# A change to a kernel

A Trainium2 kernel in raw Bass. Each change is traced through the code before it is run; then its result is given, and at the end why.

## The inputs

From the reference program:

~~~python
kernel_name = 'mk_xattn_ffn_d2_seqx_r8_c159d5'
~~~

The reference program's inputs, by name, type and shape:

~~~text
x: float32 [32, 64, 512]
ctx_4096: float32 [32, 64, 512]
mask_BxSxS2_ff1: float32 [32, 64, 64]
mask_1x1xSxS2_ff0: float32 [1, 1, 64, 64]
L0_xattn_wq: float32 [512, 4096]
L0_xattn_wk: float32 [512, 1024]
L0_xattn_wv: float32 [512, 1024]
L0_xattn_wo: float32 [4096, 512]
L0_ffn_qweight_gu: uint32 [64, 2752]
L0_ffn_qzeros_gu: uint32 [4, 344]
L0_ffn_scales_gu: float32 [4, 2752]
L0_ffn_g_idx_gu: int32 [512]
L0_ffn_qweight_down: uint32 [172, 512]
L0_ffn_qzeros_down: uint32 [10, 64]
L0_ffn_scales_down: float32 [10, 512]
L0_ffn_g_idx_down: int32 [1376]
L1_xattn_q_proj_w: float32 [4096, 512]
L1_xattn_k_proj_w: float32 [1024, 512]
L1_xattn_v_proj_w: float32 [1024, 512]
L1_xattn_o_proj_w: float32 [512, 4096]
L1_xattn_q_norm_w: float32 [128]
L1_xattn_k_norm_w: float32 [128]
L1_ffn_Wq: float32 [64, 512]
L1_ffn_Wr: float32 [48, 64]
L1_ffn_aux_keys: float32 [128, 64]
L1_ffn_aux_values: float32 [128, 512]
L1_ffn_Wvd: float32 [32, 512]
L1_ffn_Wvu: float32 [512, 32]
L1_ffn_Wu1: float32 [128, 512]
L1_ffn_bu1: float32 [128]
L1_ffn_Wu2: float32 [1, 128]
L1_ffn_bu2: float32 [1]
L1_ffn_gate_w1: float32 []
L1_ffn_gate_bias: float32 []
L1_ffn_log_rel: float32 [128]
~~~

## The kernel

This version passes the check below. Parts that the changes do not touch are left out, as marked.

~~~python
from contextlib import ExitStack
import numpy as np
import concourse.bass as bass
from concourse import mybir
F32 = mybir.dt.float32
F16 = mybir.dt.float16
BF16 = mybir.dt.bfloat16
U32 = mybir.dt.uint32
I32 = mybir.dt.int32
U8 = mybir.dt.uint8
ALU = mybir.AluOpType
ACTF = mybir.ActivationFunctionType
AX = mybir.AxisListType.X
NB, SQ, D = 32, 64, 512
T = NB * SQ
NH, NKV, DH = 32, 8, 128
KT = D // 128
TC = 512
NC = T // TC
BC = TC // SQ
INTER = 1376
# ... lines 22 to 27 left out
THREE = ((0, 0), (0, 1), (1, 0))
UNITS = [
    [(g, c) for c in range(NC) for g in range(2)] + [(g, c) for g in range(2, NKV) for c in range(NC)],
    [(g, c) for c in range(NC) for g in range(2)] + [(g, c) for g in range(2, NKV - 2) for c in range(NC)]
    + [(g, c) for c in range(NC) for g in (NKV - 2, NKV - 1)],
]
NU = len(UNITS[0])
# ... lines 35 to 38 left out
        self.handle, self.count, self.value = handle, 0, {}
    def of(self, key=None, n=1):
        self.count += n
        self.value[key] = self.count
        return self.handle
# ... lines 44 to 51 left out
        self.do, self.real, self.passed = do, real, {}
    def wait_ge(self, signal, key):
        self.wait_count(signal, signal.value[key] if self.real else 0)
    def wait_count(self, signal, n):
        if n > self.passed.get(signal, 0):
            self.passed[signal] = n
            if self.real:
                self.do.wait_ge(signal.handle, n)
def build(nc, din, out):
    ctx = ExitStack()
    with ctx:
# ... lines 63 to 65 left out
        def signal(name):
            s = Signal(ctx.enter_context(nc.semaphore("s_" + name)))
            every.append(s)
            return s
        X = sb("X", [128, T // 128, D], F32)
        CTB = sb("CTB", [128, 4096 * NC], F16)
        XTB = sb("XTB", [128, 4096 * NC], F16)
# ... lines 73 to 76 left out
        CST = sb("CST", [128, 260], F32)
        SHC = sb("SHC", [128, 1], U32)
        SML = sb("SML", [128, 704], F32)
        ONEB = sb("ONEB", [128, 2], BF16)
        IDB = sb("IDB", [128, 128], BF16)
        JUNK = sb("JUNK", [128, 2048], BF16)
        PSP = sb("PSP", [128, 2, 2, TC], F16)
        PB = [ctx.enter_context(nc.psum_tensor(f"PB{i}", [128, 512], F32)) for i in range(8)]
# ... lines 85 to 87 left out
        CT, XT = parts(CTB), parts(XTB)
        IDN = CST[:, 0:128]
# ... lines 90 to 97 left out
        def words(a, n, dt=F32):
            v = AR[:, a:a + n]
            return v if dt == F32 else v.bitcast(dt)
        QT = [words(1024 * n, 1024, F16) for n in range(2)]
        KTT_all = words(2048, 512, F16)
        KTT = [KTT_all[:, 512 * n:512 * n + 512] for n in range(2)]
        V = [[words(2560 + 512 * b + 256 * n, 256, F16).rearrange("p (t d) -> p t d", t=4) for n in range(2)]
             for b in range(2)]
        KF, KR = words(3584, 512), words(4096, 512)
        M1 = [words(a, 512) for a in (4608, 5120, 11776, 12288)]
        RT_all = words(5632, 1024)
        RT = [RT_all[:, 0:512], RT_all[:, 512:1024], words(12800, 512), words(13312, 512)]
        SS = words(6656, 1024).rearrange("p (a n) -> p a n", a=2)
        PT_all = words(7680, 1024, F16).rearrange("p (a q b n) -> p a q b n", a=2, q=2, b=4)
        PT = [PT_all[:, :, n, :, :] for n in range(2)]
        AT = [words(8704 + 1024 * n, 1024, F16).rearrange("p (h t) -> p h t", h=4) for n in range(2)]
        MK = words(10752, 1024)
# ... lines 115 to 125 stand in the diff
        def by_batch(t):
            return t.rearrange("p (b s) -> p b s", s=SQ)
# ... lines 128 to 134 left out
        def wset_of(L, g):
            return WSET[(g + L) % 2]
# ... lines 137 to 184 left out
        MXT, SMT, RCT, RSQ, HLF = sm(16), sm(16), sm(16), sm(16), sm(16)
        KSS, RSK, PWN = sm(4), sm(4), sm(4)
# ... lines 187 to 202 left out
        def eco(L, g, n):
            i = (L * NKV + g) * 2 + n
            return ECO[:, i:i + 1]
        cst_in, sh_in, mask1_in, tail_in, out_done = [signal(n) for n in ("cst_in", "sh_in", "mask1_in", "tail_in", "out_done")]
# ... lines 207 to 214 stand in the diff
                                 "at_hi", "xt_hi")]
        k_sq, q_sq, tab_hi, uq_hi, silu_ok, h_hi, t_act, x_out, squared = \
            [signal(n) for n in ("k_sq", "q_sq", "tab_hi", "uq_hi", "silu_ok", "h_hi", "t_act", "x_out", "squared")]
# ... lines 218 to 232 stand in the diff
        def w(L, g, kind):
            return ("w", L, g, kind)
# ... lines 235 to 248 left out
        STAGED = {key: areas[0] for key, areas in LOADS if areas}
# ... lines 250 to 260 stand in the diff
        def plan_prep(L, u, key, a=0, peak=3, scale=5, low=(7, 8)):
# ... lines 262 to 266 left out
        def plan_ln(L, u, i, c, early=True):
# ... lines 268 to 285 left out
        for slot, c in ((4, 1), (6, 2), (7, 3)):
# ... lines 287 to 298 left out
        for (u, slot), stage in zip(((26, 9), (27, 4), (27, 6), (27, 7), (27, 9)), range(5)):
            plan(0, u, slot, "sc", 1, stage)
        for (u, slot), stage in zip(((27, 8), (28, 4), (28, 4), (28, 5), (28, 5)), range(5)):
# ... lines 302 to 307 left out
        for k, u, slot, hi in ((0, 29, 2, 3), (1, 29, 7, 5), (2, 30, 1, 7), (3, 30, 7, 0)):
# ... lines 309 to 314 left out
        for half in range(2):
# ... lines 316 to 372 left out
        for slot, stage in enumerate((("l1_setup", 0), ("peak", ("l1",), 4), ("scale", ("l1",)), ("l1_setup", 1))):
# ... lines 374 to 407 left out
        before = {x: LN_TILES[n - 2] for n, x in enumerate(LN_TILES) if n > 1}
# ... lines 409 to 447 left out
        def sync(sp):
# ... lines 449 to 453 left out
            def gather(kind):
# ... lines 455 to 457 left out
                sp.wait_ge(v_mm, (0, u, 0))
# ... lines 459 to 462 left out
                if kind == 0:
                    sp.wait_ge(wo_mm, (0, u, 3))
                    sp.wait_ge(tab, ("zp", 0))
                    for g in range(4):
# ... lines 467 to 481 stand in the diff
                    for sig, k in spent(held[a]) if a in held else ():
# ... lines 483 to 564 left out
                        sp.do.dma_start(dst, src).then_inc(tail_in.of("tail", 16), 16)
# ... lines 566 to 575 stand in the diff
                sp.wait_ge(*((x_out, (c, t)) if (c, t) in BY_PE else (fin, (c, t))))
                sp.do.dma_start(ov[:, 4 * c + t, :], X[:, 4 * c + t, :]).then_inc(out_done.of("out", 16), 16)
            sp.wait_ge(out_done, "out")
        def tensor(pe):
            emptied = [()] * 8
            def bank(i, *after):
                for sig, key in emptied[i]:
                    pe.wait_ge(sig, key)
                emptied[i] = after
                return PB[i]
            def weights(L, g, kind):
                key = w(L, g, kind)
                pe.wait_ge(w_hi, (key, 3))
                pe.wait_ge(lo_of(key), (key, 3))
# ... lines 590 to 616 left out
            def keys_values(u, half):
# ... lines 618 to 622 left out
                for t2 in range(2):
                    tok = slice((2 * half + t2) * 128, (2 * half + t2 + 1) * 128)
                    n = 0
                    for k in range(KT):
                        for x, y in THREE:
                            m = pe.do.matmul(b[:, t2 * 256:(t2 + 1) * 256], CT[x][c][:, k, tok], wkv[y][:, k, :],
# ... lines 629 to 655 stand in the diff
                    bk = bank(4 + pair, (s_sub if by_pe else s_out, (L, u, pair)))
                    if by_pe:
# ... lines 658 to 669 stand in the diff
                for pair in range(2):
                    bk = bank(4 + pair, (pt_hi, (L, u, pair)), (pt_lo, (L, u, pair)))
                    pe.wait_ge(p_n, (L, u, pair))
                    for b2 in range(4):
                        m = pe.do.transpose(bk[:, b2 * 128:(b2 + 1) * 128], SS[:, pair, b2 * 128:(b2 + 1) * 128], IDN)
                    m.then_inc(pt_mm.of((L, u, pair)), 1)
            def output(L, u, t):
# ... lines 677 to 679 left out
                for odd in range(2):
                    pe.wait_ge(at_hi, (L, u, t // 2, odd))
                    pe.wait_ge(at_lo, (L, u, t // 2, odd))
                b = bank(WB_OUT[t], (x_add, (L, u, t)))
                n = 0
                for h in range(4):
                    for x, y in THREE:
                        m = pe.do.matmul(b[:, :], AT[x][:, h, t * 128:(t + 1) * 128], wo[y][:, h, :],
# ... lines 688 to 710 stand in the diff
                    bk = [bank(PVB[j][odd], (at_hi, (L, u, j, odd)), (at_lo, (L, u, j, odd))) for odd in range(2)]
                    for pair in range(2):
                        if by_dma(L, u):
                            pe.wait_ge(pt_in, (L, u))
# ... lines 715 to 924 left out
            def side(*where):
                for name, *a in SIDE.get(where, ()):
                    if name in STAGE:
                        STAGE[name](*a)
            def front(L, u, beside):
                if L == 0:
# ... lines 931 to 943 stand in the diff
                    front(L, u + 1, u)
                    if not by_dma(L, u):
                        turn_p(L, u)
# ... lines 947 to 956 stand in the diff
            def turn_over():
                u = NU - 1
# ... lines 959 to 1050 left out
            ln_turn(0, 0, 0)
            peak(w(0, 1, 1), 4)
# ... lines 1053 to 1063 stand in the diff
            turn_over()
            for i, (s, c) in enumerate(FFN):
# ... lines 1066 to 1071 left out
                side("f", s, c, 2)
                if s < 5:
# ... lines 1074 to 1089 stand in the diff
        def scalar(act):
            copy = ACTF.Copy
            def squares(key):
# ... lines 1093 to 1096 left out
                if squared.count:
                    act.wait_count(squared, squared.count)
# ... lines 1099 to 1162 left out
            def queries_0(u, h):
                act.wait_ge(q_add, (u, h))
                if u > 0:
                    act.wait_ge(s_mm, (0, u - 1, 1))
                act.do.activation(head_of(QT[0], h), by_batch(M1[h]), copy).then_inc(q_hi.of((0, u, h)), 1)
            def values_1(u, half):
# ... lines 1169 to 1174 left out
                if u > 0:
                    act.wait_ge(k_mul, u - 1)
                for t2 in range(2):
                    t = 2 * half + t2
                    if k_sq.count:
                        act.wait_count(k_sq, k_sq.count)
                    if u == 0 and t == 0:
                        act.wait_ge(w_lop, (w(1, 0, 2), 3))
                    act.do.activation(KSC, src[:, t2, 0:128], ACTF.Square, accum_out=KSS[:, t:t + 1]
# ... lines 1184 to 1212 stand in the diff
                    if L == 0:
                        act.wait_ge(co_ok, (0, u, 1))
                        act.do.activation(SS[:, pair, :], SS[:, pair, :], ACTF.Exp, scale=co(0, u, 1)
                                          ).then_inc(exp_ok.of((0, u, pair)), 1)
                    else:
                        act.do.activation(SS[:, pair, :], SS[:, pair, :], ACTF.Exp).then_inc(exp_ok.of((1, u, pair)), 1)
            def halved_p(L, u):
                for pair in range(2):
                    act.wait_ge(p_n, (L, u, pair))
                    if (L, u) != (0, 1):
                        act.wait_ge(pt_in, unit_before(L, u))
                    act.do.activation(PH[:, pair, :], SS[:, pair, :], copy).then_inc(ph.of((L, u, pair)), 1)
# ... lines 1225 to 1401 left out
            def side(*where):
                for name, *a in SIDE.get(where, ()):
                    if name in STAGE:
                        STAGE[name](*a)
            def front(L, u, beside):
                if L == 0:
# ... lines 1408 to 1414 left out
                    for h in range(4):
# ... lines 1416 to 1418 left out
                        if h == 1 and by_dma(0, beside):
                            halved_p(0, beside)
# ... lines 1421 to 1445 stand in the diff
                        weighed(L, u - 1)
                    front(L, u + 1, u)
                    if not by_dma(L, u):
# ... lines 1449 to 1456 stand in the diff
                u = NU - 1
# ... lines 1458 to 1558 left out
            for s, c in FFN[2:]:
# ... lines 1560 to 1564 left out
                if s < 5:
# ... lines 1566 to 1577 stand in the diff
            last_tail()
        def vector(dve):
            def small(o, a, s1, s2, op0, op1, sig=dv, key=None):
                dve.wait_count(dv, dv.count)
# ... lines 1582 to 1655 left out
            def unit_scale(L, u):
                g, c = UNITS[L][u]
                dve.wait_ge(scale_ok, ("c", c))
                if L == 0:
                    small(co(L, u, 1), power(("c", c)), eco(L, g, 0), CO_MIN, ALU.mult, ALU.max, co_ok, (L, u, 1))
                else:
                    small(co(L, u, 1), inverse(("c", c)), eco(L, g, 1), inverse(("c", c)), ALU.mult, ALU.mult, co_ok, (L, u, 1))
# ... lines 1663 to 1679 left out
            def keys_0(u):
                dve.wait_ge(kt_hi, (0, u))
                dve.do.tensor_tensor(KTT[1], KF, KTT[0], ALU.subtract).then_inc(kt_lo.of((0, u)), 1)
            def queries_0(u, h):
                dve.wait_ge(q_hi, (0, u, h))
                dve.do.tensor_tensor(head_of(QT[1], h), by_batch(M1[h]), head_of(QT[0], h), ALU.subtract
                                     ).then_inc(q_lo.of((0, u, h)), 1)
            def values_1(u, half):
                src = PB[2 + half][:, :].rearrange("p (t n) -> p t n", t=2)
                tsl = slice(2 * half, 2 * half + 2)
# ... lines 1690 to 1700 stand in the diff
                dve.do.tensor_tensor(V[u % 2][1][:, tsl, :], src[:, :, 128:256], V[u % 2][0][:, tsl, :], ALU.subtract
                                     ).then_inc(v_lo.of((1, u, half)), 1)
# ... lines 1703 to 1721 stand in the diff
                    dve.wait_ge(pl, (L, u, pair))
                else:
                    dve.wait_ge(pt_mm, (L, u, pair))
            def soft_max_0(u):
# ... lines 1726 to 1729 left out
                found = []
# ... lines 1731 to 1747 left out
                for pair in range(2):
                    dve.wait_count(dv, found[pair])
# ... lines 1750 to 1754 left out
            def soft_max_1(u):
                v = [by_batch(SS[:, pair, :]) for pair in range(2)]
# ... lines 1757 to 1777 stand in the diff
                    dve.wait_count(dv, found[pair])
                    dve.do.tensor_tensor(v[pair], v[pair], mx[pair].unsqueeze(2).to_broadcast([128, BC, SQ]), ALU.subtract
                                         ).then_inc(s_sub.of((1, u, pair)), 1)
            def soft_sum(L, u):
                summed = []
                for pair in range(2):
                    cols = slice(pair * BC, (pair + 1) * BC)
                    dve.wait_ge(exp_ok, (L, u, pair))
                    dve.do.tensor_reduce(SMT[:, cols], by_batch(SS[:, pair, :]), AX, ALU.add).then_inc(dv.of(), 1)
                    summed.append(dv.count)
                for pair in range(2):
                    cols = slice(pair * BC, (pair + 1) * BC)
                    dve.wait_count(dv, summed[pair])
                    if L or u:
                        dve.wait_ge(p_n, (L, u - 1, pair) if u else (0, NU - 1, pair))
                    dve.do.reciprocal(RCT[:, cols], SMT[:, cols]).then_inc(rcp.of((L, u, pair)), 1)
# ... lines 1794 to 2067 left out
            def r_lg():
                dve.wait_ge(t_mm, ("lg", 3))
                dve.do.tensor_scalar(LGT[:, 12:16], PB[TB_LG[3]][:, 0:4], BU2, -80.0, ALU.add, ALU.max).then_inc(t_dve.of(("lg", 3)), 1)
# ... lines 2071 to 2074 left out
            def side(*where):
                for name, *a in SIDE.get(where, ()):
# ... lines 2077 to 2084 stand in the diff
                    soft_sum(0, beside)
                    if u > 1:
# ... lines 2087 to 2089 left out
                    for h in range(4):
                        turned_q(u, h)
                        if h in (2, 3):
                            queries_0(u, h - 2)
                        side(0, beside, 1 + h)
# ... lines 2095 to 2108 stand in the diff
                        weighed(L, u - 1)
# ... lines 2110 to 2119 stand in the diff
                        queries_0(u + 1, 2)
                    if not by_dma(L, u):
                        turned_p(L, u)
# ... lines 2123 to 2132 stand in the diff
                    side(L, u, 9)
            def turn_over():
# ... lines 2135 to 2267 left out
            for i, (s, c) in enumerate(FFN):
# ... lines 2269 to 2276 left out
                    hidden(s, c, 1)
# ... lines 2278 to 2291 stand in the diff
        def gpsimd(pool):
# ... lines 2293 to 2322 left out
            def queries_0(u, h):
                pool.wait_ge(q_sin, (u, h))
                pool.wait_ge(q_cos, (u, h))
                pool.do.tensor_tensor(M1[h], M1[h], RT[h], ALU.add).then_inc(q_add.of((u, h)), 1)
            def soft_norm(L, u):
                for pair in range(2):
                    v, cols = by_batch(SS[:, pair, :]), slice(pair * BC, (pair + 1) * BC)
                    pool.wait_ge(rcp, (L, u, pair))
                    pool.do.tensor_tensor(v, v, RCT[:, cols].unsqueeze(2).to_broadcast([128, BC, SQ]), ALU.mult
                                          ).then_inc(p_n.of((L, u, pair)), 1)
            def halved_p(L, u, pair):
                pool.wait_ge(ph, (L, u, pair))
                if (L, u) != (0, 1):
                    pool.wait_ge(pt_in, unit_before(L, u))
# ... lines 2337 to 2343 stand in the diff
                kf = KF.rearrange("p (t d) -> p t d", t=4)
                pool.wait_ge(ones_ok, "half")
                pool.wait_ge(k_ms, u)
                pool.do.tensor_tensor(RSK[:, :], KSS[:, :], HLF[:, 0:4], ALU.pow).then_inc(k_pow.of(u), 1)
# ... lines 2348 to 2364 stand in the diff
                pool.wait_ge(uq_hi, (s, k))
                pool.do.tensor_tensor(GUW[pl][1][:, k, 0:2 * n], q, GUW[pl][0][:, k, 0:2 * n], ALU.subtract
                                      ).then_inc(uq_lo.of((s, k)), 1)
            def unpack_d(s, j):
                wd, pl = step_tiles(s)[j], place(s)
# ... lines 2370 to 2392 left out
            def side(*where):
                for name, *a in SIDE.get(where, ()):
                    if name in STAGE:
                        STAGE[name](*a)
            def front(L, u, beside):
                if L == 0:
# ... lines 2399 to 2401 left out
                    for h in range(4):
                        turned_q(u, h)
                        queries_0(u, h)
# ... lines 2405 to 2436 stand in the diff
                        pool.do.memset(ALL1, 1.0).then_inc(tail_one.of("ones"), 1)
# ... lines 2438 to 2473 left out
            for s, c in FFN[2:]:
# ... lines 2475 to 2477 left out
                side("f", s, c, 2)
# ... lines 2479 to 2488 stand in the diff
        programs = (sync, tensor, scalar, vector, gpsimd)
# ... lines 2490 to 2547 left out
~~~

## The check

Each version is built for the chip and then run in the instruction-level simulator with its race detector on. The run must end, and the outputs must be finite and agree with the reference within bounds. A version can fail by a data race, a semaphore race, a deadlock, NaN or inf, wrong values, a read of memory that it has not written, or a refusal by the build. The simulator fills memory that was never written with NaN and refuses most reads of bytes that still belong to an earlier tile.

## Change 1, to the kernel above

~~~diff
--- before.py
+++ after.py
@@ -115,11 +115,14 @@
         MNB = MK.bitcast(BF16)
         KHL = words(12800, 512, F16)
         KH, KL = KHL[:, 0:512], KHL[:, 512:1024]
-        SQH, SQL = MK.bitcast(BF16), RT_all.bitcast(BF16)
+        QHL = [words(a, 512, F16) for a in (10752, 11264, 5632, 6144)]
+        QT_rows = words(0, 2048, F16).rearrange("p (b n) -> p b n", b=BC)
         MASK1, WQK, KSC = KR[:, 0:64], KR[:, 128:256], KR[:, 256:384]
         QB, WB_OUT, PVB = (0, 1, 6, 7), (2, 3, 0, 2), ((0, 1), (6, 7))
-        def rows_of(t, pair, b):
-            return t[:, (pair * BC + b) * 128:(pair * BC + b + 1) * 128]
+        def rows_of(L, n, pair, b):
+            if L == 0:
+                return QT[n][:, (pair * BC + b) * 128:(pair * BC + b + 1) * 128]
+            return QT_rows[:, b, 256 * n + 128 * pair:256 * n + 128 * pair + 128]
         def head_of(t, h):
             return t.rearrange("p (a b h q) -> p a b h q", a=2, b=BC, h=2)[:, h // 2, :, h % 2, :]
         PH, PL = PSP[:, :, 0, :], PSP[:, :, 1, :]
@@ -207,8 +210,8 @@
         tab_in = [signal(f"tab_in{i}") for i in range(2)]
         x_in = [signal(f"x_in{c}") for c in range(NC)]
         landed = [signal(f"landed{i}") for i in range(8)]
-        k_mm, v_mm, q_mm, s_mm, pt_mm, pv_mm, wo_mm, kt_mm, qn_mm, ln_mm = \
-            [signal(n) for n in ("k_mm", "v_mm", "q_mm", "s_mm", "pt_mm", "pv_mm", "wo_mm", "kt_mm", "qn_mm", "ln_mm")]
+        k_mm, v_mm, q_mm, s_mm, pt_mm, pv_mm, wo_mm, ln_mm = \
+            [signal(n) for n in ("k_mm", "v_mm", "q_mm", "s_mm", "pt_mm", "pv_mm", "wo_mm", "ln_mm")]
         z_mm, gu_mm, y_mm, t_mm, row_mm = [signal(n) for n in ("z_mm", "gu_mm", "y_mm", "t_mm", "row_mm")]
         w_hi, w_sc, c_hi, k_rot, v_hi, exp_ok, q_rot, q_hi, kt_hi, pt_hi, at_hi, xt_hi = \
             [signal(n) for n in ("w_hi", "w_sc", "c_hi", "k_rot", "v_hi", "exp_ok", "q_rot", "q_hi", "kt_hi", "pt_hi",
@@ -218,15 +221,15 @@
         dv, amax, peak_ok, scale_ok, w_lo, c_lo, mask_ok, co_ok, s_out, s_sub, rcp, k_cos, v_lo, q_cos, q_lo, pt_lo = \
             [signal(n) for n in ("dv", "amax", "peak_ok", "scale_ok", "w_lo", "c_lo", "mask_ok", "co_ok", "s_out", "s_sub", "rcp", "k_cos",
                                  "v_lo", "q_cos", "q_lo", "pt_lo")]
-        at_lo, x_add, ln_eps, ln_x, xt_lo, uq, hf, tab, k_e, k_ms, kt_lo, q_ms, l1_ok, t_dve, fin = \
-            [signal(n) for n in ("at_lo", "x_add", "ln_eps", "ln_x", "xt_lo", "uq", "hf", "tab", "k_e", "k_ms", "kt_lo", "q_ms",
+        at_lo, x_add, ln_eps, ln_x, xt_lo, uq, hf, tab, k_e, k_ms, kt_lo, q_sum, q_ms, l1_ok, t_dve, fin = \
+            [signal(n) for n in ("at_lo", "x_add", "ln_eps", "ln_x", "xt_lo", "uq", "hf", "tab", "k_e", "k_ms", "kt_lo", "q_sum", "q_ms",
                                  "l1_ok", "t_dve", "fin")]
         ones_ok, w_lop, ln_rs, ln_pow, k_sin, k_add, p_n, q_sin, q_add, uq_lo, h_lo = \
             [signal(n) for n in ("ones_ok", "w_lop", "ln_rs", "ln_pow", "k_sin", "k_add", "p_n", "q_sin", "q_add",
                                  "uq_lo", "h_lo")]
         ph, pl, pt_in, kh, kl, kt_in = [signal(n) for n in ("ph", "pl", "pt_in", "kh", "kl", "kt_in")]
-        k_pow, k_mul, sql, q_pow, x_add2, tail_one = \
-            [signal(n) for n in ("k_pow", "k_mul", "sql", "q_pow", "x_add2", "tail_one")]
+        k_pow, k_mul, q_lop, q_pow, q_mul, qt_in, x_add2, tail_one = \
+            [signal(n) for n in ("k_pow", "k_mul", "q_lop", "q_pow", "q_mul", "qt_in", "x_add2", "tail_one")]
         BY_POOL = {("w", 1, 0, 0), ("w", 1, 0, 1), ("w", 1, 0, 2), ("w", 1, 1, 0), ("w", 1, 1, 1), ("w", 1, 1, 2)}
         def lo_of(key):
             return w_lop if key in BY_POOL else w_lo
@@ -250,11 +253,11 @@
         def staged(key):
             return AREA[STAGED[key]]
         def by_dma(L, u):
-            return 0 < u < NU - 1
-        def k_by_dma(L, u):
-            return L == 1 and u > 1
+            return 1 - L <= u < NU - 1
         def unit_before(L, u):
-            return (L, u - 1) if u > 1 else (L - 1, NU - 2)
+            return (L, u - 1) if u > 1 - L else (L - 1, NU - 2)
+        def halved(u, t):
+            return (q_lo, (1, u, t)) if t == 3 else (q_lop, (u, t))
         SIDE = {}
         def plan(L, u, slot, *stage):
             SIDE.setdefault((L, u, slot), []).append(stage)
@@ -467,15 +470,33 @@
                         sp.do.dma_start(ZPT[g:g + 1, :], ZPF[8 * g:8 * g + 8, :]).then_inc(tab_in[0].of("all", 16), 16)
             def turn_p(L, u):
                 for pair in range(2):
-                    sp.wait_ge(ph, (L, u, pair))
-                    sp.wait_ge(pl, (L, u, pair))
+                    turn_p_pair(L, u, pair)
+            def turn_p_pair(L, u, pair):
+                sp.wait_ge(ph, (L, u, pair))
+                sp.wait_ge(pl, (L, u, pair))
+                if u > 0:
                     sp.wait_ge(pv_mm, (L, u - 1, 1))
-                    sp.do.dma_start_transpose(out=PT_all[:, pair, :, :, :].rearrange("p q b n -> p (q b) n"),
-                                              in_=PSP[:, pair, :, :].rearrange("p q n -> p (q n)")).then_inc(pt_in.of((L, u), 16), 16)
+                else:
+                    sp.wait_ge(gu_mm, (5, NC - 1, 0, 1))
+                sp.do.dma_start_transpose(out=PT_all[:, pair, :, :, :].rearrange("p q b n -> p (q b) n"),
+                                          in_=PSP[:, pair, :, :].rearrange("p q n -> p (q n)")).then_inc(pt_in.of((L, u), 16), 16)
+            def turn_q(u, t):
+                sp.wait_ge(q_hi, (1, u, t))
+                sp.wait_ge(*halved(u, t))
+                if u > 0:
+                    sp.wait_ge(s_mm, (1, u - 1, 1))
+                else:
+                    sp.wait_ge(y_mm, (4, NC - 1, 3))
+                for half in range(2):
+                    sp.do.dma_start_transpose(out=QT_rows[:, 2 * t + half, :].rearrange("p (a q) -> p a q", a=8),
+                                              in_=QHL[t][64 * half:64 * half + 64, :]).then_inc(qt_in.of((u, t), 16), 16)
             def turn_k(u):
                 sp.wait_ge(kh, u)
                 sp.wait_ge(kl, u)
-                sp.wait_ge(s_mm, (1, u - 1, 1))
+                if u > 0:
+                    sp.wait_ge(s_mm, (1, u - 1, 1))
+                else:
+                    sp.wait_ge(y_mm, (4, NC - 1, 3))
                 sp.do.dma_start_transpose(out=KTT_all.rearrange("p (t n) -> p t n", t=8), in_=KHL).then_inc(kt_in.of(u, 16), 16)
             def bring(key, areas):
                 for a in areas:
@@ -566,10 +587,21 @@
             rest = list(LOADS)
             for L in range(2):
                 for u in range(-1, NU):
-                    if by_dma(L, u):
-                        turn_p(L, u)
-                    if k_by_dma(L, u + 1) and u + 1 < NU:
+                    if L == 0:
+                        if by_dma(L, u):
+                            turn_p(L, u)
+                    elif u < 0:
+                        for t in range(4):
+                            turn_q(0, t)
+                        turn_k(0)
+                    elif u < NU - 1:
+                        turn_p_pair(1, u, 0)
+                        turn_q(u + 1, 0)
+                        turn_p_pair(1, u, 1)
+                        turn_q(u + 1, 1)
                         turn_k(u + 1)
+                        turn_q(u + 1, 2)
+                        turn_q(u + 1, 3)
                     while rest and turn_of(rest[0]) <= (L, u):
                         bring(*rest.pop(0))
             for c, t in OUT_ORDER:
@@ -629,27 +661,41 @@
                                              start=n == 0, stop=n == 11)
                             n += 1
                 m.then_inc(v_mm.of((1, u, half)), 1)
-            def queries(L, u, h):
-                g, c = UNITS[L][u]
-                wq = wset_of(L, g)[0]
-                b = bank(QB[h], (q_cos, (u, h)) if L == 0 else (q_lo, (1, u, h)))
-                weights(L, g, 0)
-                i = 0 if L == 0 else 2
-                pe.wait_ge(xt_hi, (i, c, 3))
-                pe.wait_ge(xt_lo, (i, c, 3))
+            def queries_1(u, t):
+                g, c = UNITS[1][u]
+                wq = wset_of(1, g)[0]
+                b = bank(QB[t], (q_mul, (u, t)))
+                weights(1, g, 0)
+                pe.wait_ge(xt_hi, (2, c, t))
+                pe.wait_ge(xt_lo, (2, c, t))
+                n = 0
+                for k in range(KT):
+                    for x, y in THREE:
+                        m = pe.do.matmul(b[:, :], XT[x][c][:, k, t * 128:(t + 1) * 128], wq[y][:, k, :],
+                                         start=n == 0, stop=n == 11)
+                        n += 1
+                m.then_inc(q_mm.of((1, u, t)), 1)
+            def queries_0(u, h):
+                g, c = UNITS[0][u]
+                wq = wset_of(0, g)[0]
+                b = bank(QB[h], (q_cos, (u, h)))
+                weights(0, g, 0)
+                pe.wait_ge(xt_hi, (0, c, 3))
+                pe.wait_ge(xt_lo, (0, c, 3))
                 n = 0
                 for k in range(KT):
                     for x, y in THREE:
                         m = pe.do.matmul(b[:, :], wq[x][:, k, h * 128:(h + 1) * 128], XT[y][c][:, k, :],
                                          start=n == 0, stop=n == 11)
                         n += 1
-                m.then_inc(q_mm.of((L, u, h)), 1)
+                m.then_inc(q_mm.of((0, u, h)), 1)
             def scores(L, u):
-                if k_by_dma(L, u):
+                if L:
                     pe.wait_ge(kt_in, u)
+                    pe.wait_ge(qt_in, (u, 3))
                 else:
-                    pe.wait_ge(kt_hi, (L, u))
-                    pe.wait_ge(kt_lo, (L, u))
+                    pe.wait_ge(kt_hi, (0, u))
+                    pe.wait_ge(kt_lo, (0, u))
                 c = UNITS[L][u][1]
                 for pair in range(2):
                     by_pe = L == 0 and u in MASK_BY_PE
@@ -658,12 +704,12 @@
                         pe.wait_ge(mask_ok, c)
                         pe.wait_ge(ones_ok, "id")
                         pe.do.matmul(bk[:, :], IDB[:, :], MNB[:, c * TC:(c + 1) * TC], start=True, stop=False)
-                    for h in (2 * pair, 2 * pair + 1):
-                        pe.wait_ge(q_hi, (L, u, h))
-                        pe.wait_ge(q_lo, (L, u, h))
+                    for h in (2 * pair, 2 * pair + 1) if L == 0 else ():
+                        pe.wait_ge(q_hi, (0, u, h))
+                        pe.wait_ge(q_lo, (0, u, h))
                     for b in range(BC):
                         for n, (x, y) in enumerate(THREE):
-                            m = pe.do.matmul(bk[:, b * SQ:(b + 1) * SQ], rows_of(QT[x], pair, b),
+                            m = pe.do.matmul(bk[:, b * SQ:(b + 1) * SQ], rows_of(L, x, pair, b),
                                              KTT[y][:, b * SQ:(b + 1) * SQ], start=n == 0 and not by_pe, stop=n == 2 and (b == BC - 1 or not by_pe))
                     m.then_inc(s_mm.of((L, u, pair)), 1)
             def turn_p(L, u):
@@ -688,23 +734,6 @@
                                          start=n == 0, stop=n == 11)
                         n += 1
                 m.then_inc(wo_mm.of((L, u, t)), 1)
-            def turn_k(u):
-                b = bank(4, (kt_hi, (1, u)), (kt_lo, (1, u)))
-                pe.wait_ge(k_mul, u)
-                for t in range(4):
-                    m = pe.do.transpose(b[:, t * 128:(t + 1) * 128], KF[:, t * 128:(t + 1) * 128], IDN)
-                m.then_inc(kt_mm.of(u), 1)
-            def norm_q(u):
-                bk = bank(5, (q_ms, u))
-                pe.wait_ge(q_sq, (u, 3))
-                pe.wait_ge(sql, (u, 3))
-                pe.wait_ge(ones_ok, "ones")
-                for pair in range(2):
-                    for b in range(BC):
-                        o = bk[:, pair * BC + b:pair * BC + b + 1]
-                        for n, s in enumerate((SQH, SQL)):
-                            m = pe.do.matmul(o, rows_of(s, pair, b), ONEB[:, 0:1], start=n == 0, stop=n == 1)
-                m.then_inc(qn_mm.of(u), 1)
             def weigh(L, u):
                 vd = V[u % 2]
                 for j in range(2):
@@ -931,13 +960,14 @@
                     if u > 1:
                         keys(u)
                         values(u)
-                elif u > 1:
-                    keys_values(u, 0)
+                else:
+                    if u > 1:
+                        keys_values(u, 0)
                     keys_values(u, 1)
                 side(L, beside, 0)
-                for h in range(4):
-                    queries(L, u, h)
-                    side(L, beside, 1 + h)
+                for n in range(4):
+                    (queries_1 if L else queries_0)(u, n)
+                    side(L, beside, 1 + n)
             def units(L):
                 for u in range(NU - 1):
                     scores(L, u)
@@ -947,10 +977,6 @@
                     for t in range(4):
                         if u > 0:
                             output(L, u - 1, t)
-                        if L and t == 1 and not k_by_dma(L, u + 1):
-                            turn_k(u + 1)
-                        if L and t == 2:
-                            norm_q(u + 1)
                         side(L, u, 5 + t)
                     weigh(L, u)
                     side(L, u, 9)
@@ -1053,11 +1079,11 @@
             keep_warm(8, 0)
             ln_turn(0, 0, 1)
             keep_warm(12, 0)
-            queries(0, 0, 0)
-            queries(0, 0, 1)
+            queries_0(0, 0)
+            queries_0(0, 1)
             peak(w(0, 1, 0), 5)
-            queries(0, 0, 2)
-            queries(0, 0, 3)
+            queries_0(0, 2)
+            queries_0(0, 3)
             keys(1)
             values(1)
             units(0)
@@ -1074,16 +1100,13 @@
                     gate_up(s, c, 1)
                 down(*FFN[i - 1], (2, 3))
                 side("f", s, c, 3)
+            for t in range(4):
+                queries_1(0, t)
             keys_values(0, 0)
             keys_values(0, 1)
             down(*FFN[-1])
             ln_turn(2, 1, 1)
-            for h in range(4):
-                queries(1, 0, h)
             keys_values(1, 0)
-            turn_k(0)
-            keys_values(1, 1)
-            norm_q(0)
             units(1)
             last_unit()
             last_tail()
@@ -1184,29 +1207,25 @@
                                       ).then_inc(k_sq.of((u, t)), 1)
             def halved_k(u):
                 act.wait_ge(k_mul, u)
-                if u > 2:
+                if u > 0:
                     act.wait_ge(kt_in, u - 1)
                 act.do.activation(KH, KF, copy).then_inc(kh.of(u), 1)
-            def keys_1(u):
-                act.wait_ge(kt_mm, u)
+            def squares_1(u, t):
+                act.wait_ge(q_mm, (1, u, t))
                 if u > 0:
-                    act.wait_ge(s_mm, (1, u - 1, 1))
-                act.do.activation(KTT[0], PB[4][:, :], copy).then_inc(kt_hi.of((1, u)), 1)
-            def queries_1(u, h):
-                b, m1 = PB[QB[h]], M1[h]
-                v3 = by_batch(b[:, :])
-                act.wait_ge(q_mm, (1, u, h))
+                    act.wait_ge(q_hi, (1, u - 1, t))
+                    act.wait_ge(*halved(u - 1, t))
+                else:
+                    act.wait_ge(w_lop, (w(1, 0, 2), 3))
+                act.do.activation(M1[t], PB[QB[t]][:, :], ACTF.Square).then_inc(q_sq.of((u, t)), 1)
+            def queries_1(u, t):
+                act.wait_ge(q_mul, (u, t))
                 if u > 0:
-                    act.wait_ge(s_mm, (1, u - 1, 1))
-                    act.wait_ge(qn_mm, u - 1)
+                    act.wait_ge(qt_in, (u - 1, 3))
                 else:
                     act.wait_ge(h_lo, (5, NC - 1, 0))
-                    act.wait_ge(y_mm, (4, NC - 1, 3))
-                act.do.activation(head_of(QT[0], h), v3, copy).then_inc(q_hi.of((1, u, h)), 1)
-                if u > 0:
-                    act.wait_ge(sql, (u - 1, h))
-                act.do.activation(m1, b[:, :], ACTF.Square).then_inc(q_sq.of((u, h, 0)), 1)
-                act.do.activation(head_of(SQH, h), v3, ACTF.Square).then_inc(q_sq.of((u, h)), 1)
+                    act.wait_ge(y_mm, (5, NC - 2, 3))
+                act.do.activation(QHL[t][:, 0:512], M1[t], copy).then_inc(q_hi.of((1, u, t)), 1)
             def exponent(L, u):
                 for pair in range(2):
                     act.wait_ge(s_sub, (L, u, pair))
@@ -1421,25 +1440,21 @@
                         side(0, beside, 1 + h)
                     queries_0(u, 2)
                 else:
-                    values_1(u, 0)
-                    if beside == 0:
-                        values_1(u, 1)
-                        side(1, beside, 0)
-                        for h in range(2):
-                            queries_1(u, h)
-                            side(1, beside, 1 + h)
-                        exponent(1, beside)
-                    else:
-                        exponent(1, beside)
-                        values_1(u, 1)
-                        side(1, beside, 0)
-                    for h in range(2 if beside == 0 else 0, 4):
-                        queries_1(u, h)
-                        if h == 1 and by_dma(1, beside):
+                    if beside > 0:
+                        values_1(u, 0)
+                    exponent(1, beside)
+                    values_1(u, 1)
+                    side(1, beside, 0)
+                    for t in range(4):
+                        squares_1(u, t)
+                        if t == 0:
                             halved_p(1, beside)
-                        if h == 2 and k_by_dma(1, u):
+                        else:
+                            queries_1(u, t - 1)
+                        if t == 2:
                             halved_k(u)
-                        side(1, beside, 1 + h)
+                        side(1, beside, 1 + t)
+                    queries_1(u, 3)
             def units(L):
                 for u in range(NU - 1):
                     if u > 0:
@@ -1449,8 +1464,6 @@
                         turned_p(L, u)
                     if L == 0:
                         queries_0(u + 1, 3)
-                    elif not k_by_dma(1, u + 1):
-                        keys_1(u + 1)
                     for slot in range(5, 10):
                         side(L, u, slot)
             def turn_over():
@@ -1566,12 +1579,16 @@
                     gated(s, c, 1)
                     hidden(s, c, 1)
                 side("f", s, c, 3)
+            for t in range(4):
+                squares_1(0, t)
+                if t > 0:
+                    queries_1(0, t - 1)
             values_1(0, 0)
+            queries_1(0, 3)
             values_1(0, 1)
+            halved_k(0)
             ln_turn(2, 1, 1)
-            for h in range(4):
-                queries_1(0, h)
-            keys_1(0)
+            values_1(1, 0)
             act.do.activation(TBL, CST[:, 0:1], ACTF.Exp).then_inc(t_act.of("table"), 1)
             units(1)
             last_unit()
@@ -1690,11 +1707,8 @@
                 dve.wait_ge(k_sq, (u, 2 * half + 1))
                 dve.wait_ge(l1_ok, "w")
                 if u > 0:
-                    if k_by_dma(1, u - 1):
-                        dve.wait_ge(kh, u - 1)
-                        dve.wait_ge(kl, u - 1)
-                    else:
-                        dve.wait_ge(kt_mm, u - 1)
+                    dve.wait_ge(kh, u - 1)
+                    dve.wait_ge(kl, u - 1)
                 dve.do.tensor_tensor(KF.rearrange("p (t d) -> p t d", t=4)[:, tsl, :], src[:, :, 0:128],
                                      WQK.unsqueeze(1).to_broadcast([128, 2, 128]), ALU.mult).then_inc(k_e.of((u, half)), 1)
                 dve.wait_ge(v_hi, (1, u, half))
@@ -1703,19 +1717,20 @@
                 if half == 1:
                     dve.wait_ge(co_ok, (1, u, 1))
                     dve.do.tensor_scalar(KSS[:, :], KSS[:, :], 1.0 / DH, co(1, u, 1), ALU.mult, ALU.add).then_inc(k_ms.of(u), 1)
-            def keys_1(u):
-                dve.wait_ge(kt_hi, (1, u))
-                dve.do.tensor_tensor(KTT[1], PB[4][:, :], KTT[0], ALU.subtract).then_inc(kt_lo.of((1, u)), 1)
-            def queries_1(u, h):
-                dve.wait_ge(q_sq, (u, h))
-                dve.do.tensor_tensor(head_of(QT[1], h), by_batch(PB[QB[h]][:, :]), head_of(QT[0], h), ALU.subtract
-                                     ).then_inc(q_lo.of((1, u, h)), 1)
-            def norm_q(u):
-                g, c = UNITS[1][u]
-                dve.wait_ge(qn_mm, u)
-                if u > 0:
-                    dve.wait_ge(s_out, (1, u - 1, 1))
-                dve.do.tensor_scalar(RSQ[:, :], PB[5][:, 0:16], 1.0 / DH, eco(1, g, 0), ALU.mult, ALU.add).then_inc(q_ms.of(u), 1)
+            def sums_1(u, t):
+                g, rs = UNITS[1][u][0], RSQ[:, 4 * t:4 * t + 4]
+                dve.wait_ge(q_sq, (u, t))
+                dve.do.tensor_reduce(rs, M1[t].rearrange("p (h d) -> p h d", h=4), AX, ALU.add).then_inc(q_sum.of((u, t)), 1)
+                dve.wait_ge(q_sum, (u, t))
+                dve.do.tensor_scalar(rs, rs, 1.0 / DH, eco(1, g, 0), ALU.mult, ALU.add).then_inc(q_ms.of((u, t)), 1)
+            def queries_1(u, t):
+                dve.wait_ge(q_pow, (u, t))
+                dve.do.tensor_tensor(M1[t].rearrange("p (h d) -> p h d", h=4), PB[QB[t]][:, :].rearrange("p (h d) -> p h d", h=4),
+                                     RSQ[:, 4 * t:4 * t + 4].unsqueeze(2).to_broadcast([128, 4, DH]), ALU.mult
+                                     ).then_inc(q_mul.of((u, t)), 1)
+            def low_1(u, t):
+                dve.wait_ge(q_hi, (1, u, t))
+                dve.do.tensor_tensor(QHL[t][:, 512:1024], M1[t], QHL[t][:, 0:512], ALU.subtract).then_inc(q_lo.of((1, u, t)), 1)
             def scores_free(L, u, pair):
                 if by_dma(L, u):
                     dve.wait_ge(ph, (L, u, pair))
@@ -1757,21 +1772,14 @@
                 mx = [MXT[:, pair * BC:(pair + 1) * BC] for pair in range(2)]
                 for pair in range(2):
                     dve.wait_ge(s_mm, (1, u, pair))
-                    dve.wait_ge(q_pow, (u, 0 if u else pair))
                     if u > 0:
                         scores_free(1, u - 1, pair)
-                    dve.do.tensor_tensor(v[pair], by_batch(PB[4 + pair][:, :]),
-                                         RSQ[:, pair * BC:(pair + 1) * BC].unsqueeze(2).to_broadcast([128, BC, SQ]),
-                                         ALU.mult).then_inc(s_out.of((1, u, pair)), 1)
-                masked = []
+                    dve.do.scalar_tensor_tensor(v[pair], by_batch(PB[4 + pair][:, :]), PWN[:, 2:3],
+                                                MASK1.unsqueeze(1).to_broadcast([128, BC, SQ]), ALU.mult, ALU.add
+                                                ).then_inc(s_out.of((1, u, pair)), 1)
+                found = []
                 for pair in range(2):
                     dve.wait_ge(s_out, (1, u, pair))
-                    dve.do.scalar_tensor_tensor(v[pair], v[pair], PWN[:, 2:3], MASK1.unsqueeze(1).to_broadcast([128, BC, SQ]),
-                                                ALU.mult, ALU.add).then_inc(dv.of(), 1)
-                    masked.append(dv.count)
-                found = []
-                for pair in range(2):
-                    dve.wait_count(dv, masked[pair])
                     dve.do.tensor_reduce(mx[pair], v[pair], AX, ALU.max).then_inc(dv.of(), 1)
                     found.append(dv.count)
                 for pair in range(2):
@@ -2077,8 +2085,7 @@
                     if name in STAGE:
                         STAGE[name](*a)
             def front(L, u, beside):
-                if (L, u) != (1, 1):
-                    unit_scale(L, u)
+                unit_scale(L, u)
                 if L == 0:
                     if u > 1:
                         turned_k(u)
@@ -2095,14 +2102,13 @@
                 else:
                     if beside > 0:
                         values_1(u, 0)
-                        soft_sum(1, beside)
-                        values_1(u, 1)
-                    else:
-                        soft_sum(1, 0)
+                    soft_sum(1, beside)
+                    values_1(u, 1)
                     side(1, beside, 0)
-                    for h in range(4):
-                        queries_1(u, h)
-                        side(1, beside, 1 + h)
+                    for t in range(4):
+                        sums_1(u, t)
+                        side(1, beside, 1 + t)
+                        queries_1(u, t)
             def units(L):
                 for u in range(NU - 1):
                     if u > 0:
@@ -2110,10 +2116,6 @@
                     if L == 0:
                         soft_max_0(u)
                     else:
-                        if u == 0:
-                            unit_scale(1, 1)
-                            values_1(1, 0)
-                            values_1(1, 1)
                         soft_max_1(u)
                     front(L, u + 1, u)
                     if L == 0:
@@ -2123,10 +2125,8 @@
                     for t in range(4):
                         if u > 0:
                             output(L, u - 1, t)
-                        if L and t == 1 and not k_by_dma(1, u + 1):
-                            keys_1(u + 1)
-                        if L and t == 2:
-                            norm_q(u + 1)
+                        if L and t == 1:
+                            low_1(u + 1, 3)
                         if L == 0 and t == 2:
                             queries_0(u + 1, 3)
                         side(L, u, 5 + t)
@@ -2278,14 +2278,17 @@
                 down(*FFN[i - 1], (2, 3))
                 side("f", s, c, 3)
             unit_scale(1, 0)
+            for t in range(4):
+                sums_1(0, t)
+                if t > 0:
+                    queries_1(0, t - 1)
             values_1(0, 0)
+            queries_1(0, 3)
             values_1(0, 1)
+            low_1(0, 3)
             down(*FFN[-1])
             ln_low(2, 1, 1)
-            for h in range(4):
-                queries_1(0, h)
-            keys_1(0)
-            norm_q(0)
+            values_1(1, 0)
             units(1)
             last_unit()
             last_tail()
@@ -2337,7 +2340,7 @@
                 pool.do.tensor_tensor(PL[:, pair, :], SS[:, pair, :], PH[:, pair, :], ALU.subtract).then_inc(pl.of((L, u, pair)), 1)
             def halved_k(u):
                 pool.wait_ge(kh, u)
-                if u > 2:
+                if u > 0:
                     pool.wait_ge(kt_in, u - 1)
                 pool.do.tensor_tensor(KL, KF, KH, ALU.subtract).then_inc(kl.of(u), 1)
             def keys_1(u):
@@ -2348,17 +2351,14 @@
                 pool.wait_ge(k_pow, u)
                 pool.wait_ge(k_e, (u, 1))
                 pool.do.tensor_tensor(kf, kf, RSK[:, :].unsqueeze(2).to_broadcast([128, 4, 128]), ALU.mult).then_inc(k_mul.of(u), 1)
-            def queries_1(u, h):
-                pool.wait_ge(q_sq, (u, h))
-                if u > 0:
-                    pool.wait_ge(qn_mm, u - 1)
-                pool.do.tensor_tensor(head_of(SQL, h), by_batch(M1[h]), head_of(SQH, h), ALU.subtract).then_inc(sql.of((u, h)), 1)
-            def norm_q(u):
-                pool.wait_ge(q_ms, u)
-                n = 1 if u else 2
-                for i in range(n):
-                    cols = slice(16 // n * i, 16 // n * (i + 1))
-                    pool.do.tensor_tensor(RSQ[:, cols], RSQ[:, cols], HLF[:, cols], ALU.pow).then_inc(q_pow.of((u, i)), 1)
+            def power_1(u, t):
+                rs = RSQ[:, 4 * t:4 * t + 4]
+                pool.wait_ge(ones_ok, "half")
+                pool.wait_ge(q_ms, (u, t))
+                pool.do.tensor_tensor(rs, rs, HLF[:, 0:4], ALU.pow).then_inc(q_pow.of((u, t)), 1)
+            def queries_1(u, t):
+                pool.wait_ge(q_hi, (1, u, t))
+                pool.do.tensor_tensor(QHL[t][:, 512:1024], M1[t], QHL[t][:, 0:512], ALU.subtract).then_inc(q_lop.of((u, t)), 1)
             def unpack_hi(s, k):
                 n, pl = sum(step_tiles(s)), place(s)
                 q = AREA[0][:, 0:8 * n].rearrange("p (k f) -> p k f", k=4)[:, k, :]
@@ -2405,32 +2405,23 @@
                         if h in (1, 2) and by_dma(0, beside):
                             halved_p(0, beside, h - 1)
                         side(0, beside, 1 + h)
-                elif beside == 0:
-                    keys_1(u)
-                    side(1, beside, 0)
-                    for h in range(4):
-                        if h == 2:
-                            soft_norm(1, beside)
-                        queries_1(u, h)
-                        side(1, beside, 1 + h)
                 else:
                     soft_norm(1, beside)
                     keys_1(u)
                     side(1, beside, 0)
-                    for h in range(4):
-                        queries_1(u, h)
-                        if h == 1 and by_dma(1, beside):
-                            halved_p(1, beside, 0)
-                            halved_p(1, beside, 1)
-                        if h == 2 and k_by_dma(1, u):
+                    for t in range(4):
+                        power_1(u, t)
+                        if t > 0:
+                            queries_1(u, t - 1)
+                        if t < 2:
+                            halved_p(1, beside, t)
+                        if t == 2:
                             halved_k(u)
-                        side(1, beside, 1 + h)
+                        side(1, beside, 1 + t)
             def units(L):
                 for u in range(NU - 1):
                     front(L, u + 1, u)
                     for slot in range(5, 9):
-                        if L and slot == 7:
-                            norm_q(u + 1)
                         side(L, u, slot)
                     if (L, u) == (1, 24):
                         pool.wait_ge(lo_of(w(1, NKV - 1, 2)), (w(1, NKV - 1, 2), 3))
@@ -2479,10 +2470,12 @@
                 if s < 5:
                     hidden(s, c, 1)
                 side("f", s, c, 3)
+            for t in range(4):
+                power_1(0, t)
+                if t > 0:
+                    queries_1(0, t - 1)
             keys_1(0)
-            for h in range(4):
-                queries_1(0, h)
-            norm_q(0)
+            halved_k(0)
             units(1)
             last_unit()
             last_tail()
~~~

### Trace

1. Hunks in order.
- Areas: SQH/SQL go. `QHL` is four 512-word areas (10752, 11264, 5632, 6144). `QT_rows` is words 0 to 2048.
- Signals: `kt_mm`, `qn_mm`, `sql` go; `q_sum`, `q_lop`, `q_mul`, `qt_in` come.
- `by_dma` becomes `1 - L <= u < NU - 1`; `unit_before` follows it; `halved` is new.
- SP: `turn_p_pair`, `turn_q`, a u = 0 arm in `turn_k`, and a new order of issue.
- PE: `queries_1` gives token rows in banks 0, 1, 6, 7; `scores` waits `kt_in` and `qt_in`; `turn_k` and `norm_q` go; the order before `units(1)` moves.
- ACT: `squares_1`, `queries_1`, `halved_k` from unit 0.
- DVE: `sums_1`, `queries_1`, `low_1`; a fused scale and mask in `soft_max_1`.
- Pool: `power_1`, `queries_1`, `halved_k` from unit 0.

2. Is the transposed layout the one that scores read? `QHL[t]` is 512 words, 1024 F16 columns: hi in 0:512, lo in 512:1024, each four heads of 128. `turn_q` moves rows 64*half to 64*half+63, which is batch 2t+half, into `QT_rows[:, 2 * t + half, :]` as a = 8 groups of q = 64. Groups 0 to 3 are hi heads, 4 to 7 lo heads. `rows_of(1, n, pair, b)` takes 256n + 128pair, for 128 columns: heads 2pair and 2pair+1 of half n. For n = 1, pair = 1 that is 384 to 511, groups 6 and 7. The layout matches. Eight batches of 512 F16 fill 4096, the size of the view.

3. Are those DMAs legal? The Trainium skill (DMA page) asks for HWDGE, an SBUF destination, a 2-byte dtype, partitions in multiples of 16 and 32-byte alignment. Here the issuer is SP, the dtype F16, the rows 64, the step 128 bytes. It also warns that transposes on two streams corrupt each other; all printed ones are issued from SP, so they are one stream.

4. Can a shared DMA semaphore be met by other increments? `qt_in` gains 32 per (u, t), 128 per unit; the key keeps the later value, so (0,3) is 128 and (1,3) is 256. PE waits the full total in `pe.wait_ge(qt_in, (u, 3))`. A DMA of unit u+1 is issued only after `s_mm (1, u, 1)`, which follows PE's wait, and after `q_hi (1, u+1, t)`, which follows ACT's wait on `qt_in (u, 3)`. No later increment can fill either wait. `pt_in`: pair 0 of unit u waits `pv_mm (1, u-1, 1)`, behind PE's own `pt_in` wait. Closed.

5. `unit_before(1, 0)`: 0 > 0 is false, giving (0, 30); `by_dma(0, 30)` is true, so the key exists. `unit_before(1, 1)` is (1, 0), now by DMA. (0, 1) is still excluded by `if (L, u) != (0, 1)`. Unit 31 is not by DMA, and SP's loop issues nothing for it at u = 31, while u = 30 issues `turn_q(31, ·)` and `turn_k(31)`. The counts agree.

6. Life of M1[t] and RSQ. ACT writes squares (`q_sq`), DVE reduces them (`q_sum`), waits its own `q_sum`, scales (`q_ms`); Pool powers (`q_pow`); DVE overwrites M1 with PSUM times RSQ (`q_mul`); ACT makes hi (`q_hi`); Pool or DVE makes lo. The next `squares_1` waits `q_hi` and `halved(u - 1, t)`; for t = 3 that is `q_lo`, incremented by `low_1`, otherwise `q_lop` by Pool. Each RAW has its wait. ACT's square and DVE's multiply read the same bank, but `q_sq` to `q_pow` orders them, so there is no PSUM collision. `bank(QB[t], (q_mul, (u, t)))` holds the last reader. Output into bank 0 at t = 2 then waits `q_mul`.

7. QHL: ACT writes hi after `qt_in (u-1, 3)`; the lo writer waits `q_hi`, so it follows the old DMA too. `turn_q` waits both. KH and KL wait `kt_in (u-1)` for u > 0; KF is rewritten only after `kh` and `kl` of u-1.

8. Cycle hunt, steady state. PE: scores(u), keys_values(u+1), four queries, outputs, weigh(u). SP: pair 0 of P, turn_q(u+1,0), pair 1, turn_q 1, turn_k, turn_q 2, 3. weigh(u) needs pair 1, hence q_lop(u+1,0), hence queries_1(u+1,0), which PE has issued already. ACT: squares 0, halved_p, squares 1, hi 0, squares 2, hi 1, halved_k, squares 3, hi 2, hi 3. Pool: norm, keys_1, power 0, P-lo 0, power 1, lo 0, P-lo 1, power 2, lo 1, halved_k, power 3, lo 2. DVE: sums t, multiply t. power 1 needs squares 1, which precedes hi 0. lo 0 needs hi 0, which needs multiply 0, which needs power 0. No cycle. `low_1(u+1, 3)` waits hi 3, which depends on none of the outputs; turn_q(u+1,3) is the last of these transposes on SP and is needed first by scores(u+1).

9. Start of layer 1. PE runs `queries_1(0, t)` before `down(*FFN[-1])`. DVE multiplies 0 to 2, does values_1(0,0), then multiply 3; ACT does squares 0 to 3, hi 0 to 2, values_1(0,0), hi 3. DVE's values wait `v_hi` from ACT, and ACT's hi 3 waits a multiply that follows on DVE. No cycle. Pool: `keys_1(0)` needs `k_ms`, DVE values_1(0,1), which precedes `low_1(0,3)`. `values_1(1, 0)` waits `kh`, `kl` of 0, produced before `units(1)` on ACT and Pool; `unit_scale(1, 1)` in `front` precedes values_1(1,1), the half that needs `co_ok`.

10. FFN memory at unit 0. `QT_rows` and KTT wait `y_mm (4, NC-1, 3)`, PT waits `gu_mm (5, NC-1, 0, 1)`, QHL waits `h_lo` and `y_mm (5, NC-2, 3)`. M1 waits `w_lop` and is behind `q_mm`, hence behind every gate_up and the step-4 downs. KH at 12800 follows on ACT. The FFN's use of these words is left out, so whether each wait covers it is not visible.

11. SP now blocks at (1, -1) in `turn_q(0, t)` before `bring`. A load with turn (1, -1) needed by the FFN would deadlock. `turn_of` is left out; no printed line places such a load there.

12. `soft_max_1`: scalar_tensor_tensor with one PSUM input, an SBUF mask and an SBUF scalar; one PSUM tensor is legal on VectorE. SS is free through `scores_free(1, u-1)` on `ph` and `pl`. The q norm moved into M1, so the RSQ factor is not applied twice.

13. Weighing: no printed line yields a fault. The riskiest new access is the `QT_rows` DMA over a live operand, closed by `sp.wait_ge(s_mm, (1, u - 1, 1))` and, for the reader, `pe.wait_ge(qt_in, (u, 3))`. What remains is the unseen FFN overlap (a race) and the SP order at (1, -1) (a deadlock). The forecast is a pass.

Verdict before the run: it passes the check (chance of passing: 68 in 100).

### Result

The version passed the check. It also gave the right result on a Trainium2 chip.

## Why change 1 passed

A near version failed with a semaphore race:

~~~text
SemaphoreRace: PE (I-12629) waits for semaphore $207 s_qt_in >= 224, which can be met by SP (I-512) (incremented it to 208), SP (I-513) (incremented it to 224) and also by SP (I-516) (incremented it to 240), SP (I-517) (incremented it to 256): on hardware the wait may pass after either.
~~~

From that version to this one:

~~~diff
--- before.py
+++ after.py
@@ -693,6 +693,5 @@
                 if L:
                     pe.wait_ge(kt_in, u)
-                    for t in range(4):
-                        pe.wait_ge(qt_in, (u, t))
+                    pe.wait_ge(qt_in, (u, 3))
                 else:
                     pe.wait_ge(kt_hi, (0, u))
@@ -1223,5 +1222,5 @@
                 act.wait_ge(q_mul, (u, t))
                 if u > 0:
-                    act.wait_ge(qt_in, (u - 1, t))
+                    act.wait_ge(qt_in, (u - 1, 3))
                 else:
                     act.wait_ge(h_lo, (5, NC - 1, 0))
~~~

The easiest place to break was the shared DMA semaphore `qt_in`. Each `turn_q(u, t)` issues two transposes that add 16 each, so a unit adds 128: key (1, 2) is 224 and key (1, 3) is 256.

The near version's PE wait for 224 is the one for (1, 2) in `scores(1, 1)`. The message says I-512 and I-513 bring the count to 208 and 224, while I-516 and I-517 bring it to 240 and 256. The latter are the two transposes of t = 3, since 256 is key (1, 3), and SP issues them without waiting for those of t = 2 to finish. The DMA page states the rule: engines finish independently, so a later DMA's increments can fill an earlier DMA's count.

`pe.wait_ge(qt_in, (u, 3))` asks for the total of everything issued so far. No later increment can help meet it, because `turn_q(u + 1, t)` needs `s_mm (1, u, 1)`, which PE raises after that wait.

ACT's `act.wait_ge(qt_in, (u - 1, 3))` is likewise a full total, and `turn_q(u, t)` needs the `q_hi` that follows it. The near version's ACT wait for `(u - 1, t)` was also a partial count for t < 3, but the message names only PE: ACT reaches that wait after `exponent(1, u - 1)`, which is behind PE's waits on all of unit u - 1. The near version on a chip: not run.

The trace in hindsight. Step 4 decided it: it counted 32 per (u, t), 128 and 256 at the unit ends, and showed that neither PE's nor ACT's wait can be met by later increments. The recount agrees: 128 + 3·32 = 224 for (1, 2), 256 for (1, 3). Step 13 ranked the overwrite of `QT_rows` as riskiest, closed it by the `s_mm` wait, and cited the same full-total wait for the reader. Steps 10 and 11 rested on left-out lines: FFN memory use and `turn_of`. The pass settles that the check met no race there and no deadlock from SP blocking at (1, -1).

To carry over. When several DMAs that can be in flight together raise one semaphore, check for each wait that every DMA on that semaphore which it does not count is issued only after the wait has passed, or only after the DMAs that it counts have finished.
